# A change to a kernel

A Trainium2 kernel in raw Bass. Each change is traced through the code before it is run; then its result is given, and at the end why.

## The inputs

The reference program's inputs, by name, type and shape:

~~~text
x: float32 [2048, 256]
adj: float32 [2048, 2048]
L0_gnn_weight: float32 [256, 256]
L0_gnn_bias: float32 [256]
L0_gnn_node_w: float32 [256, 1]
L0_gnn_edge_w: float32 [256, 256]
L1_gnn_W_sa: float32 [256, 256]
L1_gnn_a_sa: float32 [1, 512]
L1_gnn_W_gcnb: float32 [256, 256]
L1_gnn_b_gcnb: float32 [256]
L1_gnn_Wa: float32 [1, 512]
L1_gnn_ba: float32 [1]
L1_gnn_Wb: float32 [1, 512]
L1_gnn_bb: float32 [1]
L2_gnn_weight: float32 [256, 256]
L3_gnn_W1: float32 [256, 512]
L3_gnn_b1: float32 [512]
L3_gnn_W2: float32 [512, 512]
L3_gnn_b2: float32 [512]
L3_gnn_W3: float32 [512, 256]
L3_gnn_b3: float32 [256]
~~~

## The kernel

This version passes the check below. Parts that the changes do not touch are left out, as marked.

~~~python
from contextlib import ExitStack
import numpy as np
import concourse.bass as bass
from concourse import mybir
F32 = mybir.dt.float32
F32R = mybir.dt.float32r
BF16 = mybir.dt.bfloat16
F16 = mybir.dt.float16
ALU = mybir.AluOpType
ACT = mybir.ActivationFunctionType
AX_X = mybir.AxisListType.X
RMAX = bass.bass_isa.ReduceOp.max
RADD = bass.bass_isa.ReduceOp.add
HI, LO = 0, 1
class Chain:
    def __init__(self, eng, sem):
        self.eng, self.sem, self.base, self.n = eng, sem, 0, 0
    def link(self, ins):
        ins.then_inc(self.sem, 1)
        self.n += 1
        self.eng.wait_ge(self.sem, self.base + self.n)
    def enter(self, i, per_round):
        self.start, self.per_round = self.base + self.n, per_round
        self.base, self.n = i * per_round + self.start, 0
    def leave(self, rounds):
        assert self.n == self.per_round, (self.n, self.per_round)
        self.base, self.n = self.start + rounds * self.per_round, 0
def wait_from(eng, sem, value):
    if not isinstance(value, int) or value > 0:
        eng.wait_ge(sem, value)
def pause(eng, turns):
    eng.sem_inc(turns, 1)
def tile(tensor, t):
    return tensor[:, bass.ds(t, 1), :].rearrange("p a d -> p (a d)")
def build(nc, x_in, adj_in, w0_in, b0_in, node_in, edge_in, wsa_in, asa_in, wg_in, bg_in,
          wa_in, ba_in, wb_in, bb_in, wl2_in, W1_in, b1_in, W2_in, b2_in, W3_in, b3_in, out):
    N, D = x_in.shape
    HID = W1_in.shape[1]
    P = 128
    T = N // P
    KD = D // P
    KH = HID // P
    CB = 512
    B = N // CB
    TB = CB // P
    HALF = N // 2
    BIG = 9.0e15
    FAR = 1.0e38
    EPS = 1e-5
    SLOPE = 0.01
    XS = 2048.0
    TOP = 16384.0
    RE = 4
    PAIRS = T // 2
    G_BANK = (6, 7, 4, 5)
    AGG_TILES = (4, 3, 3, 2, 2, 2)
    AHEAD = 3
# ... lines 58 to 61 left out
    def w_tiles(w):
        return w.rearrange("(k p) n -> p k n", p=P)
    def vec_row(v):
        return v.rearrange("(a n) -> a n", a=1).to_broadcast([P, v.shape[0]])
    ctx = ExitStack()
    with ctx:
        def sb(stack, name, shape, dt=F32):
            return stack.enter_context(nc.sbuf_tensor(name, shape, dt))
        def pair(stack, name, shape, dt=F32R):
            return [sb(stack, name + n, shape, dt) for n in ("_hi", "_lo")]
        def sem(name):
            return ctx.enter_context(nc.semaphore(name))
        adjT = sb(ctx, "adjT", [P, T, N], BF16)
        x = sb(ctx, "x", [P, T, D])
        ident = sb(ctx, "ident", [P, P])
        identb = sb(ctx, "identb", [P, P], BF16)
# ... lines 78 to 91 left out
        adjf = sb(ctx, "adjf", [P, 2, HALF])
        room = adjf[:, :, :].rearrange("p a b -> p (a b)")
        def in_room(first, *shape):
            flat = room[:, first:first + int(np.prod(shape))]
            return flat.rearrange("p (a b) -> p a b", a=shape[0]) if len(shape) == 2 else flat
# ... lines 97 to 105 left out
        hT = pair(lay0, "hT", [P, KD, N])
        sup = sb(lay0, "sup", [P, T, 2 * D], F32R)
        nl = sb(lay0, "nl", [P, T])
        nst = sb(lay0, "nst", [P, 5])
        hst = pair(lay0, "hst", [P, 2, KD, P])
        pre0 = ExitStack()
        w0x = sb(pre0, "w0x", [P, KD, D + 2])
        we = sb(pre0, "we", [P, KD, D])
        w0s = pair(pre0, "w0s", [P, KD, D + 2])
        wes = pair(pre0, "wes", [P, KD, D])
        xT0 = pair(pre0, "xT0", [P, KD, N])
        pre0.close()
        main0 = ExitStack()
        em = sb(main0, "em", [P, 2, N])
        PT = pair(main0, "PT", [P, T, P])
        adjb = sb(main0, "adjb", [P, N], BF16)
        fill = sb(main0, "fill", [P, N], BF16)
        mx = sb(main0, "mx", [P, 2, 2])
        negm = sb(main0, "negm", [P, 2])
        Z = sb(main0, "Z", [P, 2])
        rowf = sb(main0, "rowf", [P, 2, 3])
        main0.close()
        lay0.close()
        lay123 = ExitStack()
        x16 = sb(lay123, "x16", [P, 2, T, D], F16)
        agg = pair(lay123, "agg", [P, KD, CB])
        lay1 = ExitStack()
        H = pair(lay1, "H", [P, T, D + 2])
        slrow = sb(lay1, "slrow", [P, N])
        ex = sb(lay1, "ex", [P, T, 4])
        vj = sb(lay1, "vj", [P, T, 1])
# ... lines 137 to 167 left out
        F = sb(w3, "F", [P, T, D])
# ... lines 169 to 173 left out
        G = sb(lay23, "G", [P, T + AHEAD, HID])
        lay23.close()
        lay123.close()
        ps = ctx.enter_context(nc.psum_tensor("ps", [P, 8, CB], F32))
        def bank(n, cols=CB):
            return ps[:, n, 0:cols]
        def g16(t, part, c0=0, cols=HID):
            return G[:, t, :].bitcast(F16)[:, part * HID + c0:part * HID + c0 + cols]
        f16 = x16[:, :, :, :].rearrange("p a t d -> p (a t d)").rearrange("p (t c) -> p t c", t=T)
        x_landed = [sem(f"x_landed{c}") for c in range(B)]
        w0_landed, adj_landed = sem("w0_landed"), [sem(f"adj_landed{k}") for k in range(2)]
        bias1_landed = sem("bias1_landed")
        wt1_landed, wt2_landed = sem("wt1_landed"), sem("wt2_landed")
        wh_landed, w3_landed = sem("wh_landed"), sem("w3_landed")
        const_ready = sem("const_ready")
        w_ready = sem("w_ready")
        wp_hi, wp_ready = sem("wp_hi"), sem("wp_ready")
        p0_mm, p0_hi, p0_lo = sem("p0_mm"), sem("p0_hi"), sem("p0_lo")
        node_max, node_gmax, node_neg = sem("node_max"), sem("node_gmax"), sem("node_neg")
        node_exp, node_sum = sem("node_exp"), sem("node_sum")
        h_staged, e_mm, e_read, e_maxed = sem("h_staged"), sem("e_mm"), sem("e_read"), sem("e_maxed")
        adj_cast, adj_tr, adj_ev = sem("adj_cast"), sem("adj_tr"), [sem(f"adj_ev{k}") for k in range(2)]
        fill_ready, exp_done = sem("fill_ready"), sem("exp_done")
        pt_tr, pt_hi, pt_lo = sem("pt_tr"), sem("pt_hi"), sem("pt_lo")
        pv_mm, pv_read, xb_ready, xb_used = sem("pv_mm"), sem("pv_read"), sem("xb_ready"), sem("xb_used")
        y_normed = sem("y_normed")
        var_ready, rstd_ready = sem("var_ready"), sem("rstd_ready")
        turns = sem("turns")
        act_own, dve_own, pool_own = sem("act_own"), sem("dve_own"), sem("pool_own")
        l0_done, l1_done, l2_done = sem("l0_done"), sem("l1_done"), sem("l2_done")
        h1_done, h2_done = sem("h1_done"), sem("h2_done")
        conv_hi, conv_lo = sem("conv_hi"), sem("conv_lo")
        agg_mm, agg_hi, agg_lo = sem("agg_mm"), sem("agg_hi"), sem("agg_lo")
        wlb_ready = sem("wlb_ready")
        p1_mm, p1_hi, p1_lo, ex_ready = sem("p1_mm"), sem("p1_hi"), sem("p1_lo"), sem("ex_ready")
        w_exp, H_ready = sem("w_exp"), sem("H_ready")
        tm_ready, ef_ready, es_lo, e_used = sem("tm_ready"), sem("ef_ready"), sem("es_lo"), sem("e_used")
# ... lines 211 to 219 left out
        CREDITS = {"act": ((h_f, 2), (r_copied, 2), (relu_ready, TB)), "dve": ((h_lo, 2), (y2_ready, 2))}
        block = ctx.enter_context(nc.Block())
        ctx.enter_context(nc.allow_non_contiguous_dma(reason="a few columns of weights and biases"))
        @block.sync
        def _(sp):
            x_tiles = x_in.rearrange("(t p) d -> p t d", p=P)
            for c in range(B):
                sp.dma_start(x[:, TB * c:TB * c + TB, :], x_tiles[:, TB * c:TB * c + TB, :]).then_inc(x_landed[c], 16)
                if c == 0:
                    sp.dma_start(we[:, :, :], w_tiles(edge_in)).then_inc(w0_landed, 16)
                    sp.dma_start(w0x[:, :, 0:D], w_tiles(w0_in)).then_inc(w0_landed, 16)
                    sp.dma_start(w0x[:, :, D:D + 1], w_tiles(node_in)).then_inc(w0_landed, 16)
                    sp.dma_start(brow[:, :], vec_row(b0_in)).then_inc(w0_landed, 16)
            def load_adj(t):
                for k in range(2):
                    wait_from(sp, adj_cast, 2 * (t - 1) + k + 1)
                    sp.dma_start(adjf[:, k, :], adj_in[bass.ds(t * P, P), k * HALF:(k + 1) * HALF]) \
                        .then_inc(adj_landed[k], 16)
            sp.wait_ge(p0_lo, P0_GROUPS)
            load_adj(0)
            with sp.Fori(1, T) as t:
                load_adj(t)
            sp.wait_ge(adj_cast, 2 * T)
            sp.dma_start(wsx[:, :, 0:D], w_tiles(wsa_in)).then_inc(wt1_landed, 16)
            sp.dma_start(arow, asa_in.to_broadcast([P, 2 * D])).then_inc(wt1_landed, 16)
            sp.dma_start(wgx[:, :, 0:D], w_tiles(wg_in)).then_inc(wt1_landed, 16)
            for g, (w, b) in enumerate(((wa_in, ba_in), (wb_in, bb_in))):
                cols = w.rearrange("a (s k p) -> p s k a", s=2, p=P)
                sp.dma_start(wgx[:, :, D + g:D + g + 1], cols[:, 0, :, :]).then_inc(wt1_landed, 16)
                sp.dma_start(wsx[:, :, D + 2 + g:D + 3 + g], cols[:, 1, :, :]).then_inc(wt1_landed, 16)
            sp.wait_ge(l0_done, 4)
            for g, b in enumerate((ba_in, bb_in)):
                sp.dma_start(bab[:, 0, g:g + 1], vec_row(b)).then_inc(bias1_landed, 16)
            sp.dma_start(brow[:, :], vec_row(bg_in)).then_inc(bias1_landed, 16)
            sp.wait_ge(H_ready, 2)
            sp.dma_start(wlf[:, :, :], w_tiles(wl2_in)).then_inc(wt2_landed, 16)
            sp.wait_ge(l1_done, 4)
# ... lines 257 to 264 left out
            with sp.Fori(0, T // 2) as i:
                for u in range(2):
                    sp.wait_ge(y_normed, 3 * T + 2 * i + u + 1)
                    sp.dma_start(out[bass.ds((2 * i + u) * P, P), :], ob[:, u, :]).then_inc(o_stored[u], 16)
            for u in range(2):
                sp.wait_ge(o_stored[u], 16 * (T // 2))
        @block.gpsimd
        def _(pool):
# ... lines 273 to 281 left out
            def norm_factor(m, u):
                pool.wait_ge(var_ready, m + 1)
                own.link(nc.gpsimd.tensor_tensor(rstd[:, u, 0:1], mv[:, u, 1:2], epsc[:, :], ALU.add))
                nc.gpsimd.tensor_tensor(rstd[:, u, 1:2], rstd[:, u, 0:1], mhalf[:, 0:1], ALU.pow) \
                    .then_inc(rstd_ready, 1)
            def stage_h(t, u):
                wait_from(pool, e_mm, 2 * (t - 1))
                for part in (HI, LO):
                    nc.gpsimd.tensor_copy(hst[part][:, u, :, :],
                                          hT[part][:, :, bass.ds(t * P, P)].bitcast(F32)).then_inc(h_staged, 1)
            def bias_x(t, u, before=0):
                wait_from(pool, xb_used, before + t)
                nc.gpsimd.tensor_tensor(xb[:, u, :], tile(x, t), brow[:, :], ALU.add).then_inc(xb_ready, 1)
            pool.wait_ge(w0_landed, 64)
            for c in range(B):
# ... lines 297 to 320 left out
            for t in range(T):
                nc.gpsimd.tensor_scalar(x16[:, HI, t, :], x[:, t, :], XS, None, ALU.mult).then_inc(conv_hi, 1)
            pool.wait_ge(w_ready, 2)
            for part in (HI, LO):
# ... lines 325 to 363 left out
        def _(pe):
            mm = nc.tensor.matmul
            def project(to, s, cols, w, width, tiles=None):
                tiles = tiles or range(KD)
                for k in tiles:
                    for a, b in ((HI, HI), (HI, LO), (LO, HI)):
                        ins = mm(to, s[a][:, k, cols], w[b][:, k, 0:width],
                                 start=(k == 0 and (a, b) == (HI, HI)),
                                 stop=(k == tiles[-1] and a == LO))
                return ins
            pe.wait_ge(const_ready, 3)
            for n in range(P0_GROUPS):
# ... lines 376 to 384 left out
                elif n < 4 * B:
# ... lines 386 to 389 left out
                    for k in range(KD):
                        for p, q in ((HI, HI), (HI, LO), (LO, HI)):
                            ins = mm(bank(to), wes[p][:, k, o * P:(o + 1) * P], xT0[q][:, k, b * CB:(b + 1) * CB],
                                     start=(k == 0 and (p, q) == (HI, HI)), stop=(k == KD - 1 and p == LO))
                else:
                    t = n - 4 * B
                    ins = project(bank(to, D + 2), xT0, slice(t * P, (t + 1) * P), w0s, D + 2)
                ins.then_inc(p0_mm, 1)
            def scores(t, u, banks):
                pe.wait_ge(h_staged, 2 * (t + 1))
                for c in banks:
                    if c % 2 == 0:
                        wait_from(pe, e_read, 2 * (t - 1) + c // 2 + 1)
                    for k in range(KD):
                        for p, q in ((HI, HI), (HI, LO), (LO, HI)):
                            ins = mm(bank(c), hst[p][:, u, k, :], hT[q][:, k, c * CB:(c + 1) * CB],
                                     start=(k == 0 and (p, q) == (HI, HI)), stop=(k == KD - 1 and p == LO))
                    if c % 2:
                        ins.then_inc(e_mm, 1)
            def adj_transpose(t, k):
                pe.wait_ge(adj_cast, 2 * t + k + 1)
                wait_from(pe, adj_ev[1 - k], t + k)
                to = ps[:, 6, :].bitcast(BF16)
                for j in range(T // 2):
                    c = k * HALF + j * P
                    ins = nc.tensor.transpose(to[:, j * P:(j + 1) * P], adjb[:, c:c + P], identb[:, :])
                ins.then_inc(adj_tr, 1)
            def weighted(t, u, between=lambda: None, after=lambda: None):
                def turn(g):
                    n = t * TB + g
                    if g == 0:
                        pe.wait_ge(exp_done, t + 1)
                    wait_from(pe, pt_lo, n - 1)
                    for j in range(4):
                        jt = 4 * g + j
                        ins = nc.tensor.transpose(ps[:, 4 + g % 2, j * P:(j + 1) * P],
                                                  em[:, u, jt * P:(jt + 1) * P], ident[:, :])
                    ins.then_inc(pt_tr, 1)
                def times(g):
                    pe.wait_ge(pt_lo, t * TB + g + 1)
                    if g == 0:
                        wait_from(pe, pv_read, t)
                    for j in range(4):
                        jt = 4 * g + j
                        for part in ((HI, LO) if jt == 0 else (LO, HI)):
                            if part == HI:
                                ins = mm(bank(7), PT[HI][:, jt, :], sup[:, jt, :], start=(jt == 0),
                                         stop=(jt == T - 1))
                            else:
                                ins = mm(bank(7, D), PT[LO][:, jt, :], sup[:, jt, 0:D], start=False, stop=False,
                                         skip_group_check=True)
                    return ins
                turn(0)
                turn(1)
                between()
                times(0)
                turn(2)
                times(1)
                turn(3)
                times(2)
                after()
                times(3).then_inc(pv_mm, 1)
            def round0(t, u):
                if isinstance(t, int) and t == 0:
                    scores(t, u, range(B))
                    adj_transpose(t, 0)
                    adj_transpose(t, 1)
                    return
                scores(t, u, range(B - 1))
                def between():
                    scores(t, u, (B - 1,))
                    adj_transpose(t, 0)
                weighted(t - 1, 1 - u, between, lambda: adj_transpose(t, 1))
            round0(0, 0)
            round0(1, 1)
            with pe.Fori(0, T // 2 - 1) as i:
                for u in range(2):
                    round0(2 * i + 2 + u, u)
            weighted(T - 1, 1)
            pe.drain().then_inc(l0_done, 1)
            pe.wait_ge(l0_done, 4)
            for n in range(P1_GROUPS):
                if n >= 4:
                    pe.wait_ge(p1_hi, n - 3)
                    pe.wait_ge(p1_lo, min(n - 3, P1_SPLITS))
                to = n % 4
                if n < 2 * B:
                    b, f = n // KD, n % KD
                    for k in range(TB):
                        ins = nc.tensor.transpose(ps[:, to, k * P:(k + 1) * P],
                                                  x[:, b * TB + k, f * P:(f + 1) * P], ident[:, :])
                elif n < P1_SPLITS:
# ... lines 482 to 494 left out
                ins.then_inc(p1_mm, 1)
            def aggregate_tiles(layer, b, f, jts, diag=False):
                for jt in jts:
                    if jt == 0:
# ... lines 499 to 513 left out
                    if jt == T - 1:
                        ins.then_inc(agg_mm, 1)
            def aggregate(layer, b, f, diag=False):
                aggregate_tiles(layer, b, f, range(T), diag)
            def attend(b, pair):
                pe.wait_ge(es_lo, b * PAIRS + pair + 1)
                if pair == 0:
                    wait_from(pe, z_ready, b * TB)
                for jt in (2 * pair, 2 * pair + 1):
                    for k in range(TB):
                        for p, q in ((HI, HI), (HI, LO), (LO, HI)):
                            ins = mm(bank(k, D + 2), es[p][:, jt % RE, k * P:(k + 1) * P], H[q][:, jt, :],
                                     start=(jt == 0 and (p, q) == (HI, HI)), stop=(jt == T - 1 and p == LO))
                ins.then_inc(e_used, 1)
            def neighbours(b):
                pe.wait_ge(agg_lo, (b + 1) * KD)
                for k in range(TB):
                    project(bank(G_BANK[k], D + 2), agg, slice(k * P, (k + 1) * P), wgs, D + 2).then_inc(g_mm, 1)
            def block1(b):
                first = 0
                wait_from(pe, g_ev, b * TB)
                for pair in range(PAIRS):
                    if pair < len(AGG_TILES):
                        for jt in range(first, first + AGG_TILES[pair]):
                            for f in range(KD):
                                aggregate_tiles(0, b, f, (jt,))
                        first += AGG_TILES[pair]
                    attend(b, pair)
                    if pair == len(AGG_TILES) - 1:
                        neighbours(b)
            pe.wait_ge(H_ready, 2)
            block1(0)
            with pe.Fori(1, B) as b:
                block1(b)
            pe.drain().then_inc(l1_done, 1)
            def out2(b):
                pe.wait_ge(w_ready, 3)
                for k in range(TB):
                    if k == 0:
                        pe.wait_ge(agg_lo, (B + b + 1) * KD)
                    pe.wait_ge(relu_ready, TB + (b - 1) * TB + k + 1)
                    project(bank(k, D), agg, slice(k * P, (k + 1) * P), wls, D).then_inc(o2_mm, 1)
            for jt in range(T):
                for f in range(KD):
                    aggregate_tiles(1, 0, f, (jt,), diag=True)
            with pe.Fori(1, B) as b:
                aggregate(1, b, 0, diag=True)
                out2(b - 1)
                aggregate(1, b, 1, diag=True)
            out2(B - 1)
            pe.drain().then_inc(l2_done, 1)
            def hidden1(b):
                pe.wait_ge(agg_lo, (2 * B + b + 1) * KD)
                for o in range(KH):
                    pe.wait_ge(h_f, 2 + b * KH + o - 1)
                    for k in range(KD):
                        for p, q in ((HI, HI), (HI, LO), (LO, HI)):
                            ins = mm(bank(o % 2), W1s[p][:, k, o * P:(o + 1) * P], agg[q][:, k, :],
                                     start=(k == 0 and (p, q) == (HI, HI)), stop=(k == KD - 1 and p == LO))
                    ins.then_inc(h_mm, 1)
            def rows(b, ws, width):
                for k in range(TB):
                    n = b * TB + k
                    pe.wait_ge(r_copied, 2 + n - 1)
                    for o in range(KH):
                        if k == 0:
                            pe.wait_ge(h_lo, 2 + b * KH + o + 1)
                        for p, q in ((HI, HI), (HI, LO), (LO, HI)):
                            ins = mm(bank(2 + k % 2, width), hh[p][:, o, k * P:(k + 1) * P], ws[q][:, o, :],
                                     start=(o == 0 and (p, q) == (HI, HI)), stop=(o == KH - 1 and p == LO))
                    ins.then_inc(r_mm, 1)
# ... lines 585 to 596 left out
            def hidden2(b, o):
                pe.wait_ge(h_f, 2 + (B + b - 1) * KH + o + 1)
                for jt in range(T):
                    for part in (HI, LO):
                        ins = mm(bank(4 + o), g16(jt, part, o * P, P), adjT[:, jt, bass.ds(b * CB, CB)],
                                 start=(jt == 0 and part == HI), stop=(jt == T - 1 and part == LO))
                ins.then_inc(h_mm, 1)
# ... lines 604 to 619 left out
            def out3(t, u):
                wait_from(pe, o3_read, t - 1)
                for jt in range(T):
                    if isinstance(t, int) and t == 0:
                        pe.wait_ge(c3_lo, T + jt + 1)
                    ins = mm(bank(u), adjT[:, jt, bass.ds(t * P, P)], f16[:, jt, :], start=(jt == 0),
                             stop=(jt == T - 1))
                ins.then_inc(o3_mm, 1)
            out3(0, 0)
            out3(1, 1)
            with pe.Fori(1, T // 2) as i:
                for u in range(2):
                    out3(2 * i + u, u)
        @block.scalar
        def _(act):
            own = Chain(act, act_own)
            for s, n in CREDITS["act"]:
                act.sem_inc(s, n)
            run = nc.scalar.activation
            for n in range(P0_GROUPS):
                act.wait_ge(p0_mm, n + 1)
                b, f, t = n // KD % B, n % KD, n - 4 * B
                to = (xT0[HI][:, f, b * CB:(b + 1) * CB] if n < 2 * B else
                      hT[HI][:, f, b * CB:(b + 1) * CB] if n < 4 * B else sup[:, t, 0:D])
                run(to, bank(4 + n % 4, CB if n < 4 * B else D), ACT.Copy).then_inc(p0_hi, 1)
            def cast(t):
                for k in range(2):
                    act.wait_ge(adj_landed[k], 16 * (t + 1))
                    wait_from(act, adj_tr, 2 * (t - 1) + k + 1)
                    wait_from(act, fill_ready, t)
                    run(adjb[:, k * HALF:(k + 1) * HALF], adjf[:, k, :], ACT.Copy,
                        accum_out=tile(deg, t)[:, k:k + 1]).then_inc(adj_cast, 1)
            def pt_high(t, g):
                act.wait_ge(pt_tr, t * TB + g + 1)
                run(PT[HI][:, 4 * g:4 * g + 4, :], bank(4 + g % 2).rearrange("p (a b) -> p a b", b=P), ACT.Copy) \
                    .then_inc(pt_hi, 1)
            def round0(t, u, more=True):
                if not (isinstance(t, int) and t == 0):
                    for g in range(4):
                        pt_high(t - 1, g)
                act.wait_ge(e_maxed, t + 1)
                wait_from(act, pv_read, t - 1)
                run(em[:, u, :], em[:, u, :], ACT.Exp, bias=negm[:, u:u + 1], accum_out=Z[:, u:u + 1]) \
                    .then_inc(exp_done, 1)
                act.wait_ge(adj_tr, 2 * t + 2)
                run(adjT[:, T // 2:T, bass.ds(t * P, P)],
                    ps[:, 6, :].bitcast(BF16).rearrange("p (a b) -> p a b", b=P), ACT.Copy).then_inc(adj_ev[1], 1)
                if more:
                    cast(t + 1)
            cast(0)
            act.wait_ge(node_neg, 1)
            run(nl[:, :], nl[:, :], ACT.Exp, bias=nst[:, 2:3], accum_out=nst[:, 3:4]).then_inc(node_exp, 1)
            round0(0, 0)
            round0(1, 1)
            with act.Fori(1, T // 2 - 1) as i:
                for u in range(2):
                    round0(2 * i + u, u)
            round0(T - 2, 0)
            round0(T - 1, 1, more=False)
            for g in range(4):
                pt_high(T - 1, g)
            act.drain().then_inc(l0_done, 1)
            act.wait_ge(l0_done, 4)
            for n in range(P1_GROUPS):
                act.wait_ge(p1_mm, n + 1)
                b, f, t = n // KD, n % KD, n - 2 * B
                if n < 2 * B:
                    run(xT1[HI][:, f, b * CB:(b + 1) * CB], bank(n % 4), ACT.Copy).then_inc(p1_hi, 1)
                elif n < P1_SPLITS:
                    own.link(run(vj[:, t, :], ps[:, n % 4, D:D + 1], ACT.Exp, scale=-SLOPE))
                    run(H[HI][:, t, 0:D], bank(n % 4, D), ACT.Copy, scale=vj[:, t, :]).then_inc(p1_hi, 1)
                else:
                    b = n - P1_SPLITS
                    run(slrow[:, b * CB:(b + 1) * CB], bank(n % 4), ACT.Copy).then_inc(p1_hi, 1)
            run(H[HI][:, :, D:D + 1], vj[:, :, :], ACT.Copy).then_inc(H_ready, 1)
            act.wait_ge(ex_ready, 1)
            run(wi[:, :], ex[:, :, 1], ACT.Exp, scale=SLOPE).then_inc(w_exp, 1)
            def agg_high(layer, b, f):
                act.wait_ge(agg_mm, (layer * B + b) * KD + f + 1)
                run(agg[HI][:, f, :], bank(4 + f), ACT.Copy, scale=1.0 / XS).then_inc(agg_hi, 1)
            def edge_exp(b, pair):
                n, s = b * PAIRS + pair, slice(2 * pair % RE, 2 * pair % RE + 2)
                act.wait_ge(tm_ready, 2 * (n + 1))
                wait_from(act, e_used, n + 1 - RE // 2)
                run(es[HI][:, s, :], tm[:, s, :], ACT.Exp, scale=SLOPE - 1.0)
                wait_from(act, es_lo, n + 1 - RE // 2)
                run(ef[:, s, :], tm[:, s, :], ACT.Exp, scale=SLOPE - 1.0).then_inc(ef_ready, 1)
            def gates(b):
                act.wait_ge(g_ev, (b + 1) * TB)
                run(gate[:, :, :], gate[:, :, :], ACT.Tanh, scale=0.5).then_inc(gate_tanh, 1)
            def gated(b):
                act.wait_ge(gate_ready, b + 1)
                for k in range(TB):
                    run(g4[:, k, :], g4[:, k, :], ACT.Copy, scale=gate[:, k, 1:2]).then_inc(gated_ready, 1)
            def sigmoid(b, k):
                m = b * TB + k
                act.wait_ge(z_ready, m + 1)
                own.link(run(z[:, k, :], z[:, k, :], ACT.Tanh, scale=0.5))
                act.wait_ge(y_normed, T + m - 1)
                run(y[:, k % 2, :], z[:, k, :], ACT.Copy, scale=0.5, bias=0.5).then_inc(sig_ready, 1)
            def block1(b):
                for pair in range(2, PAIRS):
                    if not (isinstance(b, int) and b == 0) and pair - 2 < TB:
                        sigmoid(b - 1, pair - 2)
                    edge_exp(b, pair)
                    if pair == 6:
                        for f in range(KD):
                            agg_high(0, b, f)
                gates(b)
                if not (isinstance(b, int) and b == B - 1):
                    edge_exp(b + 1, 0)
                gated(b)
                if not (isinstance(b, int) and b == B - 1):
                    edge_exp(b + 1, 1)
# ... lines 734 to 742 left out
            def conv_high(layer, t, scale):
                if t >= T - TB:
                    act.wait_ge(y_normed, layer * T + t + 1)
                run(x16[:, HI, t, :], x[:, t, :], ACT.Copy, scale=scale).then_inc(conv_hi, 1)
            act.wait_ge(agg_mm, B * KD)
            act.wait_ge(dsc_ready, 1)
# ... lines 749 to 753 left out
            def relu2(b, tiles=range(TB)):
                for k in tiles:
                    n = b * TB + k
                    act.wait_ge(o2_mm, n + 1)
                    act.wait_ge(y2_ready, 2 + n - 1)
                    run(xb[:, k % 2, :], bank(k, D), ACT.Relu, scale=dinv[:, bass.ds(n, 1)]).then_inc(relu_ready, 1)
            agg_high(1, 0, 0)
            with act.Fori(1, B) as b:
# ... lines 762 to 773 left out
            for f, s in ((W1f[:, :, :], W1s), (W2f, W2s)):
                run(s[HI][:, :, :], f, ACT.Copy).then_inc(wp_hi, 1)
            act.drain().then_inc(l2_done, 1)
            act.wait_ge(l2_done, 4)
            act.wait_ge(wh_landed, 80)
            def hidden(b, o, frm, bias, scale):
                n = b * KH + o
                act.wait_ge(h_mm, n + 1)
                run(hh[HI][:, o, :], bank(frm), ACT.Relu, bias=bias[:, o:o + 1], scale=scale)
                act.wait_ge(h_lo, 2 + n - 1)
                run(hf[:, o % 2, :], bank(frm), ACT.Relu, bias=bias[:, o:o + 1], scale=scale).then_inc(h_f, 1)
            def rows(b, to, first, width):
                for k in range(TB):
                    act.wait_ge(r_mm, b * TB + k + 1)
                    run(tile(to, b * TB + k + first), bank(2 + k % 2, width), ACT.Copy).then_inc(r_copied, 1)
            def mid(b):
                for o in range(KH):
                    hidden(b, o, o % 2, b1c, 1.0)
                rows(b, G, AHEAD, HID)
# ... lines 793 to 801 left out
            for t in range(T):
                wait_from(act, c3_lo, t - AHEAD + 1)
                run(g16(t, HI), G[:, t + AHEAD, :], ACT.Copy, scale=g1[:, 2:3]).then_inc(c3_hi, 1)
            act.wait_ge(h1_done, 4)
            for o in range(KH):
# ... lines 807 to 814 left out
            for t in range(T):
                run(f16[:, t, 0:D], F[:, t, :], ACT.Copy, scale=g1[:, 2:3]).then_inc(c3_hi, 1)
        @block.vector
        def _(dve):
# ... lines 819 to 822 left out
            def split(full, parts):
                own.link(nc.vector.tensor_copy(parts[HI][:, :, :], full))
                own.link(tt(parts[LO][:, :, :], full, parts[HI][:, :, :].bitcast(F32), ALU.subtract))
            def low(to, frm, high):
                return tt(to, frm, high.bitcast(F32), ALU.subtract)
            def normed(m, u, to):
                dve.wait_ge(rstd_ready, m + 1)
                ts(to, y[:, u, :], mv[:, u, 0:1], rstd[:, u, 1:2], ALU.subtract, ALU.mult).then_inc(y_normed, 1)
            def y_free(m):
                dve.wait_ge(y_normed, m - 1)
            def moments(u):
                own.link(nc.vector.bn_stats(stats[:, u, :], y[:, u, :]))
                pause(dve, turns)
                nc.vector.bn_aggr(mv[:, u, :], stats[:, u, :]).then_inc(var_ready, 1)
            dve.wait_ge(w0_landed, 64)
            dve.wait_ge(const_ready, 3)
# ... lines 839 to 841 left out
            for n in range(P0_GROUPS):
# ... lines 843 to 848 left out
                else:
                    own.link(nc.vector.tensor_copy(nl[:, t:t + 1], ps[:, 4 + n % 4, D:D + 1]))
                    low(sup[:, t, D:2 * D], bank(4 + n % 4, D), sup[:, t, 0:D]).then_inc(p0_lo, 1)
            nc.vector.reduce_max(nst[:, 0:1], nl[:, :], AX_X).then_inc(node_max, 1)
            dve.wait_ge(node_gmax, 1)
            ts(nst[:, 2:3], nst[:, 1:2], -1.0, None, ALU.mult).then_inc(node_neg, 1)
            def masked_max(t, u, h):
                dve.wait_ge(e_mm, 2 * t + h + 1)
                wait_from(dve, pv_mm, t - 1)
                pause(dve, turns)
                banks = ps[:, 2 * h:2 * h + 2, :].rearrange("p a b -> p (a b)")
                cols = slice(h * HALF, (h + 1) * HALF)
                nc.vector.tensor_tensor_reduce(out=em[:, u, cols], in0=banks, in1=fill[:, cols], scale=1.0,
                                               scalar=-3.0e38, op0=ALU.add, op1=ALU.max,
                                               accum_out=mx[:, u, h:h + 1]).then_inc(e_read, 1)
            def pt_low(t, g):
                dve.wait_ge(pt_hi, t * TB + g + 1)
                c = slice(4 * g, 4 * g + 4)
                low(PT[LO][:, c, :], bank(4 + g % 2).rearrange("p (a b) -> p a b", b=P), PT[HI][:, c, :]) \
                    .then_inc(pt_lo, 1)
            def final0(t, u):
                dve.wait_ge(exp_done, t + 1)
                own.link(ts(rowf[:, u, 0:1], negm[:, u:u + 1], BIG / 2, nl[:, bass.ds(t, 1)], ALU.is_lt, ALU.mult))
                own.link(nc.vector.reciprocal(rowf[:, u, 1:2], Z[:, u:u + 1]))
                own.link(tt(rowf[:, u, 2:3], rowf[:, u, 0:1], rowf[:, u, 1:2], ALU.mult))
                dve.wait_ge(pv_mm, t + 1)
                dve.wait_ge(xb_ready, t + 1)
                stt(y[:, u, :], bank(7, D), rowf[:, u, 2:3], xb[:, u, :], ALU.mult, ALU.add).then_inc(xb_used, 1)
                dve.wait_ge(xb_used, t + 1)
                stt(y[:, u, :], ps[:, 7, D:2 * D], rowf[:, u, 2:3], y[:, u, :], ALU.mult, ALU.add) \
                    .then_inc(pv_read, 1)
                dve.wait_ge(pv_read, t + 1)
                moments(u)
            def round0(t, u):
                first = isinstance(t, int) and t == 0
                if not (isinstance(t, int) and t < 2):
                    normed(t - 2, u, tile(x, t - 2))
                dve.wait_ge(adj_cast, 2 * t + 2)
                ts(fill[:, :], adjb[:, :], -1.0, BIG, ALU.add, ALU.mult).then_inc(fill_ready, 1)
                dve.wait_ge(fill_ready, t + 1)
                masked_max(t, u, 0)
                if not first:
                    pt_low(t - 1, 0)
                    pt_low(t - 1, 1)
                masked_max(t, u, 1)
                dve.wait_ge(e_read, 2 * t + 2)
                ts(negm[:, u:u + 1], mx[:, u, 0:1], mx[:, u, 1:2], -1.0, ALU.max, ALU.mult).then_inc(e_maxed, 1)
                if not first:
                    pt_low(t - 1, 2)
                dve.wait_ge(adj_tr, 2 * t + 1)
                nc.vector.tensor_copy(adjT[:, 0:T // 2, bass.ds(t * P, P)],
                                      ps[:, 6, :].bitcast(BF16).rearrange("p (a b) -> p a b", b=P)) \
                    .then_inc(adj_ev[0], 1)
                if not first:
                    pt_low(t - 1, 3)
                    final0(t - 1, 1 - u)
            LINKS0 = 4
            round0(0, 0)
            dve.wait_ge(node_sum, 1)
            own.link(nc.vector.reciprocal(nst[:, 3:4], nst[:, 4:5]))
            own.link(ts(nl[:, :], nl[:, :], nst[:, 3:4], None, ALU.mult))
            round0(1, 1)
            with dve.Fori(0, T // 2 - 1) as i:
                own.enter(i, 2 * LINKS0)
                for u in range(2):
                    round0(2 * i + 2 + u, u)
            own.leave(T // 2 - 1)
            normed(T - 2, 0, x[:, T - 2, :])
# ... lines 917 to 919 left out
            for k in range(KD):
                for g, c in ((0, D), (1, 0)):
                    own.link(nc.vector.tensor_tensor_reduce(
                        out=scr, in0=wsx[:, k, 0:D], in1=arow[:, c:c + D], scale=1.0, scalar=0.0,
                        op0=ALU.mult, op1=ALU.add, accum_out=wsx[:, k, D + g:D + g + 1]))
            final0(T - 1, 1)
            normed(T - 1, 1, x[:, T - 1, :])
# ... lines 927 to 935 left out
            for n in range(2 * B, P1_SPLITS):
# ... lines 937 to 939 left out
                stt(H[LO][:, t, 0:D], bank(n % 4, D), vj[:, t, :], H[HI][:, t, 0:D].bitcast(F32),
                    ALU.mult, ALU.subtract).then_inc(p1_lo, 1)
                dve.wait_ge(conv_hi, t + 1)
                stt(x16[:, LO, t, :], x[:, t, :], XS, x16[:, HI, t, :], ALU.mult, ALU.subtract) \
# ... lines 944 to 952 left out
            dve.wait_ge(dinv_ready, 1)
            ts(dsc[:, :], dinv[:, :], XS, None, ALU.mult).then_inc(dsc_ready, 1)
            dve.wait_ge(w_exp, 1)
            own.link(ts(wi[:, :], wi[:, :], EPS, None, ALU.mult))
            dve.wait_ge(p1_mm, P1_GROUPS)
            dve.wait_ge(p1_hi, P1_GROUPS)
            def agg_low(layer, b, f):
                dve.wait_ge(agg_hi, (layer * B + b) * KD + f + 1)
                stt(agg[LO][:, f, :], bank(4 + f), 1.0 / XS, agg[HI][:, f, :].bitcast(F32),
                    ALU.mult, ALU.subtract).then_inc(agg_lo, 1)
            def edge_scores(b, pair):
                j0 = 2 * pair
                own.link(ts(nb[:, :, :], adjT[:, j0:j0 + 2, bass.ds(b * CB, CB)], -1.0, -FAR, ALU.add, ALU.mult))
                wait_from(dve, ef_ready, b * PAIRS + pair + 1 - RE // 2)
                for jt in (j0, j0 + 1):
                    stt(tm[:, jt % RE, :], slrow[:, bass.ds(b * CB, CB)], ex[:, jt, 0:1], nb[:, jt % 2, :],
                        ALU.add, ALU.max).then_inc(tm_ready, 1)
                dve.wait_ge(tm_ready, 2 * (b * PAIRS + pair + 1))
            def edge_low(b, pair):
                n, s = b * PAIRS + pair, slice(2 * pair % RE, 2 * pair % RE + 2)
                dve.wait_ge(ef_ready, n + 1)
                wait_from(dve, e_used, n + 1 - RE // 2)
                low(es[LO][:, s, :], ef[:, s, :], es[HI][:, s, :]).then_inc(es_lo, 1)
            def neighbours(b):
                for k in range(TB):
                    n = b * TB + k
                    dve.wait_ge(g_mm, n + 1)
                    own.link(tt(g4[:, k, :], bank(G_BANK[k], D), brow[:, :], ALU.add))
                    tt(gate[:, k, :], ps[:, G_BANK[k], D:D + 2], tile(ex, n)[:, 2:4], ALU.add).then_inc(g_ev, 1)
            def make_gates(b):
                dve.wait_ge(gate_tanh, b + 1)
                ts(gate[:, :, :], gate[:, :, :], 0.5, 0.5, ALU.mult, ALU.add).then_inc(gate_ready, 1)
            def joined(b):
                dve.wait_ge(e_used, (b + 1) * PAIRS)
# ... lines 987 to 998 left out
            def residual(b, k):
                n = b * TB + k
                dve.wait_ge(sig_ready, n + 1)
                own.link(tt(y[:, k % 2, :], y[:, k % 2, :], tile(x, n), ALU.add))
                moments(k % 2)
                if k:
                    normed(T + n - 1, (k - 1) % 2, tile(x, n - 1))
                if k == TB - 1:
                    normed(T + n, k % 2, tile(x, n))
            LINKS1 = PAIRS + TB + 3 + 2 * TB
            def block1(b):
                last = isinstance(b, int) and b == B - 1
                for pair in range(2, PAIRS):
                    edge_scores(b, pair)
                    if pair > 2:
                        edge_low(b, pair - 1)
                    if not (isinstance(b, int) and b == 0) and pair - 2 < TB:
                        residual(b - 1, pair - 2)
                    if pair == 6:
                        for f in range(KD):
                            agg_low(0, b, f)
                neighbours(b)
                edge_low(b, PAIRS - 1)
                if not last:
                    edge_scores(b + 1, 0)
                make_gates(b)
                if last:
                    for t in range(4):
                        conv_low(1, t, dsc[:, t:t + 1])
                else:
                    edge_low(b + 1, 0)
                joined(b)
                if not last:
                    edge_scores(b + 1, 1)
                    edge_low(b + 1, 1)
            def conv_low(layer, t, scale):
                dve.wait_ge(conv_hi, layer * T + t + 1)
                stt(x16[:, LO, t, :], x[:, t, :], scale, x16[:, HI, t, :], ALU.mult, ALU.subtract) \
                    .then_inc(conv_lo, 1)
            edge_scores(0, 0)
            edge_scores(0, 1)
            edge_low(0, 0)
            edge_low(0, 1)
            block1(0)
            with dve.Fori(1, B - 1) as b:
                own.enter(b - 1, LINKS1)
                block1(b)
            own.leave(B - 2)
            block1(B - 1)
            for k in range(TB):
                conv_low(1, 4 + 2 * k, dsc[:, 4 + 2 * k:5 + 2 * k])
                conv_low(1, 5 + 2 * k, dsc[:, 5 + 2 * k:6 + 2 * k])
                residual(B - 1, k)
            for t in range(T - TB, T):
                conv_low(1, t, dsc[:, t:t + 1])
            dve.drain().then_inc(l1_done, 1)
            dve.wait_ge(l1_done, 4)
            dve.wait_ge(wt2_landed, 16)
            own.link(nc.vector.tensor_copy(wls[HI][:, :, :], wlf[:, :, :]))
            low(wls[LO][:, :, :], wlf[:, :, :], wls[HI][:, :, :]).then_inc(w_ready, 1)
            def block2(b, between=lambda k: None):
                for k in range(TB):
                    n = b * TB + k
# ... lines 1062 to 1064 left out
                    y_free(2 * T + n)
                    tt(y[:, k % 2, :], xb[:, k % 2, :], tile(x, n), ALU.add).then_inc(y2_ready, 1)
                    dve.wait_ge(y2_ready, 2 + n + 1)
                    moments(k % 2)
# ... lines 1069 to 1087 left out
            def hidden_low(b):
                for o in range(KH):
                    dve.wait_ge(h_f, 2 + b * KH + o + 1)
                    low(hh[LO][:, o, :], hf[:, o % 2, :], hh[HI][:, o, :]).then_inc(h_lo, 1)
            def rows_max(b, of, ahead, first=0):
                for k in range(TB):
                    n = b * TB + k
                    dve.wait_ge(r_copied, 2 + n + 1)
                    nc.vector.tensor_reduce(gm[:, bass.ds(n - first, 1)], tile(of, n - first + ahead), AX_X,
                                            ALU.max, apply_absolute_value=True).then_inc(r_maxed, 1)
            def scales(n):
                nc.vector.reduce_max(g1[:, 0:1], gm[:, :], AX_X).then_inc(tmax_ready, 1)
                dve.wait_ge(gmax_ready, n)
                own.link(ts(g1[:, 3:4], g1[:, 1:2], 1e-30, 1.0 / TOP, ALU.max, ALU.mult))
                nc.vector.reciprocal(g1[:, 2:3], g1[:, 3:4]).then_inc(scale_ready, 1)
            agg_low(2, 0, 0)
            with dve.Fori(1, B) as b:
# ... lines 1105 to 1130 left out
            def final3(t, u):
                y_free(3 * T + t)
                dve.wait_ge(o3_mm, t + 1)
                dve.wait_ge(xb_ready, T + t + 1)
                stt(y[:, u, :], bank(u, D), g1[:, 3:4], xb[:, u, :], ALU.mult, ALU.add).then_inc(xb_used, 1)
                dve.wait_ge(xb_used, T + t + 1)
                stt(y[:, u, :], ps[:, u, D:2 * D], g1[:, 3:4], y[:, u, :], ALU.mult, ALU.add).then_inc(o3_read, 1)
                dve.wait_ge(o3_read, t + 1)
                moments(u)
            def store3(t, u, stored):
                wait_from(dve, o_stored[u], 16 * stored)
                normed(3 * T + t, u, ob[:, u, :])
# ... lines 1143 to 1145 left out
            def pair3(i):
                final3(2 * i, 0)
                store3(2 * i - 1, 1, i - 1)
                final3(2 * i + 1, 1)
                store3(2 * i, 0, i)
# ... lines 1151 to 1157 left out
_INS = ['x', 'adj', 'L0_gnn_weight', 'L0_gnn_bias', 'L0_gnn_node_w', 'L0_gnn_edge_w', 'L1_gnn_W_sa', 'L1_gnn_a_sa',
        'L1_gnn_W_gcnb', 'L1_gnn_b_gcnb', 'L1_gnn_Wa', 'L1_gnn_ba', 'L1_gnn_Wb', 'L1_gnn_bb', 'L2_gnn_weight',
        'L3_gnn_W1', 'L3_gnn_b1', 'L3_gnn_W2', 'L3_gnn_b2', 'L3_gnn_W3', 'L3_gnn_b3']
def kernel(**inputs):
    import concourse.bacc as bacc
    from concourse.bass_utils import run_bass_kernel_spmd
    nc = bacc.Bacc("TRN2", target_bir_lowering=False, num_devices=1)
    arrays, args = {}, []
    for name in _INS:
        a = np.ascontiguousarray(inputs[name])
        arrays[f"in_{name}"] = a
        args.append(nc.dram_tensor(f"in_{name}", a.shape, mybir.dt.from_np(a.dtype), kind="ExternalInput").ap())
    out = nc.dram_tensor("out", inputs["x"].shape, F32, kind="ExternalOutput").ap()
    build(nc, *args, out)
    return run_bass_kernel_spmd(nc, [arrays], core_ids=[0]).results[0]["out"]
~~~

## The check

Each version is built for the chip and then run in the instruction-level simulator with its race detector on. The run must end, and the outputs must be finite and agree with the reference within bounds. A version can fail by a data race, a semaphore race, a deadlock, NaN or inf, wrong values, a read of memory that it has not written, or a refusal by the build. The simulator fills memory that was never written with NaN and refuses most reads of bytes that still belong to an earlier tile. The race detector takes semaphore waits and drains, with what follows from them, as order. Queue order serves between TensorE's matmuls and transposes, except in the row-tile case below; on another engine it does not order a compute instruction's write after an earlier compute instruction's read, whatever the distance. It also counts as data races, when nothing orders them, two engines on one PSUM bank and 32-partition quadrant, reads included; two matmuls from different row tiles of one tiling mode into one bank and quadrant; and two Pool instructions in which different Q7 cores both read or both write the same 16 partitions, the cores being counted from each operand's start partition. A wait on an engine's compute instruction covers its earlier compute instructions. Most reads of SBUF or PSUM bytes last written under another tensor's name are refused, padding included.

## Change 1, to the kernel above

~~~diff
--- before.py
+++ after.py
@@ -118,7 +118,7 @@
         main0 = ExitStack()
         em = sb(main0, "em", [P, 2, N])
         PT = pair(main0, "PT", [P, T, P])
-        adjb = sb(main0, "adjb", [P, N], BF16)
+        adjb = sb(main0, "adjb", [P, 2, N], BF16)
         fill = sb(main0, "fill", [P, N], BF16)
         mx = sb(main0, "mx", [P, 2, 2])
         negm = sb(main0, "negm", [P, 2])
@@ -192,7 +192,7 @@
         node_max, node_gmax, node_neg = sem("node_max"), sem("node_gmax"), sem("node_neg")
         node_exp, node_sum = sem("node_exp"), sem("node_sum")
         h_staged, e_mm, e_read, e_maxed = sem("h_staged"), sem("e_mm"), sem("e_read"), sem("e_maxed")
-        adj_cast, adj_tr, adj_ev = sem("adj_cast"), sem("adj_tr"), [sem(f"adj_ev{k}") for k in range(2)]
+        adj_cast, adjT_landed = sem("adj_cast"), sem("adjT_landed")
         fill_ready, exp_done = sem("fill_ready"), sem("exp_done")
         pt_tr, pt_hi, pt_lo = sem("pt_tr"), sem("pt_hi"), sem("pt_lo")
         pv_mm, pv_read, xb_ready, xb_used = sem("pv_mm"), sem("pv_read"), sem("xb_ready"), sem("xb_used")
@@ -235,10 +235,18 @@
                     wait_from(sp, adj_cast, 2 * (t - 1) + k + 1)
                     sp.dma_start(adjf[:, k, :], adj_in[bass.ds(t * P, P), k * HALF:(k + 1) * HALF]) \
                         .then_inc(adj_landed[k], 16)
+            def transpose_adj(t, u):
+                sp.wait_ge(adj_cast, 2 * t + 2)
+                sp.dma_start_transpose(adjT[:, :, bass.ds(t * P, P)], adjb[:, u, :]).then_inc(adjT_landed, 16)
             sp.wait_ge(p0_lo, P0_GROUPS)
             load_adj(0)
-            with sp.Fori(1, T) as t:
-                load_adj(t)
+            load_adj(1)
+            transpose_adj(0, 0)
+            with sp.Fori(0, T // 2 - 1) as i:
+                for u in range(2):
+                    load_adj(2 * i + 2 + u)
+                    transpose_adj(2 * i + 1 + u, 1 - u)
+            transpose_adj(T - 1, 1)
             sp.wait_ge(adj_cast, 2 * T)
             sp.dma_start(wsx[:, :, 0:D], w_tiles(wsa_in)).then_inc(wt1_landed, 16)
             sp.dma_start(arow, asa_in.to_broadcast([P, 2 * D])).then_inc(wt1_landed, 16)
@@ -406,15 +414,7 @@
                                      start=(k == 0 and (p, q) == (HI, HI)), stop=(k == KD - 1 and p == LO))
                     if c % 2:
                         ins.then_inc(e_mm, 1)
-            def adj_transpose(t, k):
-                pe.wait_ge(adj_cast, 2 * t + k + 1)
-                wait_from(pe, adj_ev[1 - k], t + k)
-                to = ps[:, 6, :].bitcast(BF16)
-                for j in range(T // 2):
-                    c = k * HALF + j * P
-                    ins = nc.tensor.transpose(to[:, j * P:(j + 1) * P], adjb[:, c:c + P], identb[:, :])
-                ins.then_inc(adj_tr, 1)
-            def weighted(t, u, between=lambda: None, after=lambda: None):
+            def weighted(t, u, between=lambda: None):
                 def turn(g):
                     n = t * TB + g
                     if g == 0:
@@ -447,19 +447,13 @@
                 times(1)
                 turn(3)
                 times(2)
-                after()
                 times(3).then_inc(pv_mm, 1)
             def round0(t, u):
                 if isinstance(t, int) and t == 0:
                     scores(t, u, range(B))
-                    adj_transpose(t, 0)
-                    adj_transpose(t, 1)
                     return
                 scores(t, u, range(B - 1))
-                def between():
-                    scores(t, u, (B - 1,))
-                    adj_transpose(t, 0)
-                weighted(t - 1, 1 - u, between, lambda: adj_transpose(t, 1))
+                weighted(t - 1, 1 - u, lambda: scores(t, u, (B - 1,)))
             round0(0, 0)
             round0(1, 1)
             with pe.Fori(0, T // 2 - 1) as i:
@@ -542,6 +536,7 @@
                     if pair == len(AGG_TILES) - 1:
                         neighbours(b)
             pe.wait_ge(H_ready, 2)
+            pe.wait_ge(adjT_landed, 16 * T)
             block1(0)
             with pe.Fori(1, B) as b:
                 block1(b)
@@ -642,12 +637,12 @@
                 to = (xT0[HI][:, f, b * CB:(b + 1) * CB] if n < 2 * B else
                       hT[HI][:, f, b * CB:(b + 1) * CB] if n < 4 * B else sup[:, t, 0:D])
                 run(to, bank(4 + n % 4, CB if n < 4 * B else D), ACT.Copy).then_inc(p0_hi, 1)
-            def cast(t):
+            def cast(t, u):
+                wait_from(act, adjT_landed, 16 * (t - 1))
+                wait_from(act, fill_ready, t - 1)
                 for k in range(2):
                     act.wait_ge(adj_landed[k], 16 * (t + 1))
-                    wait_from(act, adj_tr, 2 * (t - 1) + k + 1)
-                    wait_from(act, fill_ready, t)
-                    run(adjb[:, k * HALF:(k + 1) * HALF], adjf[:, k, :], ACT.Copy,
+                    run(adjb[:, u, k * HALF:(k + 1) * HALF], adjf[:, k, :], ACT.Copy,
                         accum_out=tile(deg, t)[:, k:k + 1]).then_inc(adj_cast, 1)
             def pt_high(t, g):
                 act.wait_ge(pt_tr, t * TB + g + 1)
@@ -661,12 +656,9 @@
                 wait_from(act, pv_read, t - 1)
                 run(em[:, u, :], em[:, u, :], ACT.Exp, bias=negm[:, u:u + 1], accum_out=Z[:, u:u + 1]) \
                     .then_inc(exp_done, 1)
-                act.wait_ge(adj_tr, 2 * t + 2)
-                run(adjT[:, T // 2:T, bass.ds(t * P, P)],
-                    ps[:, 6, :].bitcast(BF16).rearrange("p (a b) -> p a b", b=P), ACT.Copy).then_inc(adj_ev[1], 1)
                 if more:
-                    cast(t + 1)
-            cast(0)
+                    cast(t + 1, 1 - u)
+            cast(0, 0)
             act.wait_ge(node_neg, 1)
             run(nl[:, :], nl[:, :], ACT.Exp, bias=nst[:, 2:3], accum_out=nst[:, 3:4]).then_inc(node_exp, 1)
             round0(0, 0)
@@ -884,7 +876,7 @@
                 if not (isinstance(t, int) and t < 2):
                     normed(t - 2, u, tile(x, t - 2))
                 dve.wait_ge(adj_cast, 2 * t + 2)
-                ts(fill[:, :], adjb[:, :], -1.0, BIG, ALU.add, ALU.mult).then_inc(fill_ready, 1)
+                ts(fill[:, :], adjb[:, u, :], -1.0, BIG, ALU.add, ALU.mult).then_inc(fill_ready, 1)
                 dve.wait_ge(fill_ready, t + 1)
                 masked_max(t, u, 0)
                 if not first:
@@ -895,10 +887,6 @@
                 ts(negm[:, u:u + 1], mx[:, u, 0:1], mx[:, u, 1:2], -1.0, ALU.max, ALU.mult).then_inc(e_maxed, 1)
                 if not first:
                     pt_low(t - 1, 2)
-                dve.wait_ge(adj_tr, 2 * t + 1)
-                nc.vector.tensor_copy(adjT[:, 0:T // 2, bass.ds(t * P, P)],
-                                      ps[:, 6, :].bitcast(BF16).rearrange("p (a b) -> p a b", b=P)) \
-                    .then_inc(adj_ev[0], 1)
                 if not first:
                     pt_low(t - 1, 3)
                     final0(t - 1, 1 - u)
@@ -1035,6 +1023,7 @@
                 dve.wait_ge(conv_hi, layer * T + t + 1)
                 stt(x16[:, LO, t, :], x[:, t, :], scale, x16[:, HI, t, :], ALU.mult, ALU.subtract) \
                     .then_inc(conv_lo, 1)
+            dve.wait_ge(adjT_landed, 16 * T)
             edge_scores(0, 0)
             edge_scores(0, 1)
             edge_low(0, 0)
~~~

### Trace

1. Hunks in order.
- `adjb` goes from [P, N] to [P, 2, N] BF16 in `main0`.
- `adj_tr` and `adj_ev[0..1]` go; `adjT_landed` comes.
- SP gains `transpose_adj`: `dma_start_transpose` from `adjb[:, u, :]` to `adjT[:, :, t*P..]`, +16 on `adjT_landed`. The load loop is reordered around it.
- PE loses `adj_transpose` (bank 6) and the `after` hook, and gains a wait for `16 * T` before `block1(0)`.
- ACT: `cast` takes a slot `u` and new waits; the evacuation of bank 6 goes.
- DVE: `fill` reads `adjb[:, u, :]`; its evacuation of bank 6 goes; a wait for `16 * T` is added before `edge_scores(0, 0)`.

2. Sizes. `AGG_TILES` sums to 16, so T = 16 and N = 2048; with two D-wide halves in one bank and KD = 2, D = 256.
Bytes per partition of `main0` after the change: em 16384, PT 16384, adjb 8192, fill 4096, mx 16, negm 8, Z 8, rowf 24, in all 45112.
`pre0`, which shares that place: w0x 2064, we 2048, w0s 4128, wes 4096, xT0 32768, in all 45104.
The old `main0` was 41016, so the lay0 peak was set by `pre0`, and it rises by only 8 bytes before padding.
The printed `ctx` tensors are 65536 + 16384 + 512 + 256 + 8192 = 90880, and lay0 is 32768 + 32768 + 64 + 20 + 4096 = 69716. With 45112 that is 205708 of about 212992. The left-out `ctx` tensors already fitted beside 45104, so a refusal for space is unlikely.

3. Is the new half of `adjb` safe over the dead `xT0`? `cast(0, 0)` waits `adj_landed[k]`, and SP issues that load only after `sp.wait_ge(p0_lo, P0_GROUPS)`. That closes the aliasing at the start.

4. Is the transpose legal? It is issued on SP, the dtype is bf16, the destination is SBUF, and there are 128 partitions. The Trainium skill limits plain DMA transposes to the hardware-generated path, 2-byte types and an SBUF destination, all of which hold. Only SP issues transposes, so no second transposing stream appears. Out [128, 16, 128] from in [128, 2048] puts column j*128+p at partition p, block j, the same layout that the removed PE transposes gave. How the builder treats the register offset in the output is not shown; nothing printed argues against it.

5. Deadlock? SP's order is load 0, load 1, T0, load 2, T1, load 3, T2, up to load 15, T14, T15.
`load_adj(2)` needs `adj_cast` 3 and 4, that is `cast(1, 1)`, which follows exp 0 on ACT and needs nothing of `adjT_landed` (value 0 is skipped).
`cast(2, 0)` needs T0, issued before load 2. In general `cast(t)` needs T(t-2), which stands before load t on SP. The last, T15, needs `adj_cast` 32, given by `cast(15, 1)` in `round0(14, 0)`. No cycle.

6. Slot reuse by `fill`: `cast(t, u)` overwrites the slot of t-2 and waits `fill_ready >= t-1`, so fill 0..t-2 have read it. For t = 2 that is 1 and for t = 15 it is 14; both are the right counts. `cast(t+1, 1 - u)` in `round0(t, u)` keeps slot = t mod 2.

7. Slot reuse by the transposes: `wait_from(act, adjT_landed, 16 * (t - 1))` is meant to say that T0..T(t-2) have read `adjb`. Can an increment of another transpose meet it?
For t = 2 the value is 16. T0 is issued after `adj_cast >= 2`. T1 is issued after `sp.wait_ge(adj_cast, 4)`, which needs only `cast(1, 1)`; that cast has no `adjT_landed` wait, and SP never waits for `adjT_landed` at all. So T1 may be in flight while T0 is not complete.
The Trainium skill says that DMAs on one queue do not complete in order, that a DMA's semaphore climbs as up to 16 engines finish separately, and that two DMAs in flight on one semaphore let a count be met by the later one's early completions.
Here 16 can be some engines of T0 plus some of T1. `cast(2, 0)` could then pass this wait while T0 still reads slot 0.

8. Does another edge order T0 before T1 or before this wait? T1's issue is gated by `adj_cast` 4, produced by ACT after `adj_landed[k] >= 32` and exp 0. Load 1 was issued before T0. None of these follow from T0's completion.
A middle trip: `cast(8, 0)` waits 112, meaning T0..T6. T7 is issued after `adj_cast >= 16`, which is `cast(7, 1)`, and that one waited only for 96, meaning T0..T5. So T6 and T7 may both be in flight at the wait for 112. At t = 15, the wait for 224 has T13 and T14 in the same position. Every iteration from t = 2 has this.
The loads differ: `load_adj(t)` waits for `adj_cast` of t-1, which waited for the landing of t-1, so each `adj_landed[k]` has one DMA in flight. `o_stored[u]` likewise has one semaphore per slot.

9. The waits for `16 * T` = 256 on PE and DVE are totals, so no mixture can meet them early. They precede the printed adjT reads in `edge_scores` and `block1`.

10. Removed waits. Bank 6 has no round-0 user now. Bank 4's first reuse in `turn(0)` follows `exp_done`, then `e_maxed`, then DVE past P0. WAR on `fill` is still closed by `dve.wait_ge(e_read, 2 * t + 2)`. `LINKS0` remains 3 + 1 = 4.

11. The layer's end: `l0_done` has four contributors, and none of them waits for `adjT_landed` at 256. `adjb` lies at about bytes 102484 to 110676 above the `ctx` end, and lay1 tensors may be written there once `l0_done` reaches 4. The printed lay1 tensors end near 66112; `xT1` and others are in left-out lines, so an overlap is possible but cannot be settled.

12. Weighing: the count on `adjT_landed` is ambiguous from `cast(2, 0)` onward, structurally and on every schedule, and is met long before the possible aliasing of step 11. Any overwrite of `adjb` would be a consequence of the same wait. The forecast is a semaphore race on `adjT_landed`; a data race on `adjb` or its aliased bytes is second.

Verdict before the run: it fails with a semaphore race (chance of passing: 14 in 100).

### Result

The version failed with a semaphore race.

~~~text
SemaphoreRace: Activation (I-3835) waits for semaphore $129 adjT_landed >= 16, which can be met by SP (I-68) (incremented it to 16) and also by SP (I-107) (incremented it to 32): on hardware the wait may pass after either.
~~~

## Trying a fix

Step 7 found it: Activation's `adjT_landed >= 16` is the wait of `cast(2, 0)`; SP's increments to 16 and 32 are T0 and T1. Each `adjb` slot needs its own semaphore. Step 11's doubt about the layer's end, if it holds, also needs a wait before `l0_done`.

~~~diff
--- before.py
+++ after.py
@@ -193,5 +193,5 @@
         node_exp, node_sum = sem("node_exp"), sem("node_sum")
         h_staged, e_mm, e_read, e_maxed = sem("h_staged"), sem("e_mm"), sem("e_read"), sem("e_maxed")
-        adj_cast, adjT_landed = sem("adj_cast"), sem("adjT_landed")
+        adj_cast, adjT_landed = sem("adj_cast"), [sem(f"adjT_landed{k}") for k in range(2)]
         fill_ready, exp_done = sem("fill_ready"), sem("exp_done")
         pt_tr, pt_hi, pt_lo = sem("pt_tr"), sem("pt_hi"), sem("pt_lo")
@@ -238,5 +238,5 @@
             def transpose_adj(t, u):
                 sp.wait_ge(adj_cast, 2 * t + 2)
-                sp.dma_start_transpose(adjT[:, :, bass.ds(t * P, P)], adjb[:, u, :]).then_inc(adjT_landed, 16)
+                sp.dma_start_transpose(adjT[:, :, bass.ds(t * P, P)], adjb[:, u, :]).then_inc(adjT_landed[u], 16)
             sp.wait_ge(p0_lo, P0_GROUPS)
             load_adj(0)
@@ -537,5 +537,6 @@
                         neighbours(b)
             pe.wait_ge(H_ready, 2)
-            pe.wait_ge(adjT_landed, 16 * T)
+            for k in range(2):
+                pe.wait_ge(adjT_landed[k], 16 * (T // 2))
             block1(0)
             with pe.Fori(1, B) as b:
@@ -639,5 +640,5 @@
                 run(to, bank(4 + n % 4, CB if n < 4 * B else D), ACT.Copy).then_inc(p0_hi, 1)
             def cast(t, u):
-                wait_from(act, adjT_landed, 16 * (t - 1))
+                wait_from(act, adjT_landed[u], 8 * (t - u))
                 wait_from(act, fill_ready, t - 1)
                 for k in range(2):
@@ -671,4 +672,6 @@
             for g in range(4):
                 pt_high(T - 1, g)
+            for k in range(2):
+                act.wait_ge(adjT_landed[k], 16 * (T // 2))
             act.drain().then_inc(l0_done, 1)
             act.wait_ge(l0_done, 4)
@@ -1024,5 +1027,6 @@
                 stt(x16[:, LO, t, :], x[:, t, :], scale, x16[:, HI, t, :], ALU.mult, ALU.subtract) \
                     .then_inc(conv_lo, 1)
-            dve.wait_ge(adjT_landed, 16 * T)
+            for k in range(2):
+                dve.wait_ge(adjT_landed[k], 16 * (T // 2))
             edge_scores(0, 0)
             edge_scores(0, 1)
~~~

For tile t in slot u, `8 * (t - u)` counts the slot's earlier transposes: 16 at t = 2 and 3, 112 at 14 and 15. The next transpose of that slot is issued only after its cast, so one is in flight per semaphore. Totals are 128 each, and no transpose depends on `l0_done`, so no deadlock appears. Remaining risks are the transpose's values and aliases in left-out lines, which the first fault may have hidden. Chance of passing: 80 in 100.

The patched version passed the check.

The run confirms that the semaphore race is gone; the patched version was not run on a chip. Per-slot counts cure it. "also needs a wait before `l0_done`" guesses at left-out lines, as step 11 could not settle an overlap. It orders more than the race requires. "needs its own semaphore" is too strong: making SP await each transpose would also serve.

## Why change 1 failed

The Trainium skill's DMA page gives the rule: two DMAs in flight on one semaphore can fill a count early. It reports stale data on trn2 from that. Before the change, the last PE transpose of each half was counted on `adj_tr`, in order, before the cast reused that half of `adjb`.

The trace in hindsight. The forecast was right, and steps 7 and 8 decided it; their counts, 112 for T0 to T6 and 224 for T0 to T13, recount correctly. Step 4 left the builder's handling of the register offset open; the patched version keeps the same transpose, and its pass settles that for the build and simulator. Step 2's unprinted tensors were a guess, and the same pass settles the space. Step 11 rested on left-out lines. The patched version puts T14 and T15 before `l0_done`, so its pass does not show whether those bytes overlapped.

To carry over. When a wait on a DMA semaphore frees a buffer slot, check whether a later DMA on the same semaphore can be issued both before that wait has passed and before the DMAs that it counts have completed; if it can, the count does not name the DMA that freed the slot. It is enough that the later DMA is ordered after either one.
